# A change to a kernel

A Trainium2 kernel in raw Bass. Each change is traced through the code before it is run; then its result is given, and at the end why.

## The inputs

From the reference program:

~~~python
kernel_name = 'mk_cond_resid_d4_seqx_r4_c98ce7'
~~~

The reference program's inputs, by name, type and shape:

~~~text
x: float32 [32, 64, 1024]
itok_B_0_15: int32 [32]
itok_B_0_2: int32 [32]
itok_B_0_7: int32 [32]
L0_cond_weights: float32 [16, 64, 64]
L1_cond_W: float32 [1024, 1024]
L1_cond_lora_A: float32 [16, 1024, 16]
L1_cond_lora_B: float32 [16, 16, 1024]
L2_cond_W: float32 [1024, 1024]
L2_cond_lora_A: float32 [5, 1024, 32]
L2_cond_lora_B_w: float32 [1024, 32]
L3_cond_W: float32 [1024, 1024]
L3_cond_Wr: float32 [8, 1024]
L3_cond_A: float32 [8, 16, 1024]
L3_cond_B: float32 [8, 1024, 16]
~~~

## The kernel

This version passes the check below. Parts that the changes do not touch are left out, as marked.

~~~python
from contextlib import ExitStack
import concourse.bass as bass
from concourse import mybir
F32 = mybir.dt.float32
F32R = mybir.dt.float32r
I32 = mybir.dt.int32
U32 = mybir.dt.uint32
ALU = mybir.AluOpType
ACT = mybir.ActivationFunctionType
P = 128
BANK = 512
LANG_BIAS = 5.0
SCALE2 = 16 / 32
SCALE3 = 32.0 / 16.0
def cond_resid_kernel(nc, x, idx_adapter, idx_labeler, idx_language, w0, w1, a1, w2, a2, b2, w3, b3, out):
    B, T, D = out.shape
    _, NA, _, R1 = a1.shape
# ... lines 18 to 20 left out
    K = D // P
# ... lines 22 to 28 left out
    XC = D + EC
# ... lines 30 to 37 left out
    ACC_A = 3 * (K + 1)
    ACC_B = 3 * LORA
    def f32(ap):
        return ap.bitcast(F32)
# ... lines 42 to 50 left out
    BASE = 16512
    KH = K // 2
    HALF = 4 * KH * BANK
    X0 = BASE
# ... lines 55 to 62 left out
    def at(name, shape, dtype, offset):
        return nc.alloc_sbuf_tensor_at(name, shape, dtype, offset=offset)
    def pair(name, shape, offset):
        size = 4
        for n in shape[1:]:
            size *= n
        return at(name + "_hi", shape, F32R, offset), at(name + "_lo", shape, F32R, offset + size)
    W2S = pair("w2s", [P, K, D], X0)
    EM = pair("em", [P, K, XC], E0)
# ... lines 72 to 79 stand in the diff
    graw = [at("graw0", [P, K, F3C], F32, RAW0), at("graw1", [P, K, F3C], F32, RAW0),
            at("graw2", [P, K, XC], F32, E0)[:, :, 2 * F3C:2 * F3C + WIDTH_A[2]]]
    a2raw = at("a2raw", [P, NL, K, R2], F32, TMP0)
    B2X = pair("b2x", [P, K, SEG2], XB0)
    b1stage = [[at(f"b1stage{n}_{z}", [P, BANK], F32R, Z0 + 2048 * (2 * n + z)) for z in range(2)] for n in range(3 * LORA)]
    W1T = [pair("w1t0", [P, K, P], XA0), pair("w1t1", [P, K, P], XB0)]
    raw = [at(f"raw{n}", [P, K, P], F32, RAW0 + 4096 * n) for n in range(2)]
    tmp = at("tmp", [P, KH, P], F32, TMP0)
    TBC = at("tbc", [P, K, C3], F32, TBC0)
    KF = KH - 1
# ... lines 90 to 92 left out
    def raw_front(name):
        h, c = QUARTER[name]
        return MRF[:, :, h, c, :]
    def raw_back(name):
        h, c = QUARTER[name]
        return EF[1][:, 2 * h + c, RIGHT_COLS]
    def m_row(j, name):
        h, c = QUARTER[name]
        return MRF[:, j, h, c, :] if j < KF else raw_back(name)
    def low_front(name):
        h, c = QUARTER[name]
        return MLF[:, :, h, c, :]
# ... lines 105 to 114 stand in the diff
        return EM[z][:, TOP if name[1] == "1" else LOWER, LEFT_COLS if name[2] == "1" else RIGHT_COLS]
    def e_right(name, z, k):
        if name[0] == "t":
            return TE[int(name[1]) - 1][z][:, k, :]
        return EM[z][:, (0 if name[1] == "1" else KH) + k, LEFT_COLS if name[2] == "1" else RIGHT_COLS]
# ... lines 120 to 127 left out
    CS = [blocks_of(EM[0][:, z, RIGHT_COLS]) for z in range(2)]
# ... lines 129 to 170 left out
    b2s = small("b2s", [SEG2, D + C3], F32R)
    h1T = [small(f"h1T{s}", [2 * SEG1, P], F32R) for s in range(2)]
    at_gh = q[0]
    gh = small("gh", [P, E, R3])
    GHT = [pair("ght0", [P, P], TBC0 + 3072), [at(f"ght1_{z}", [P, P], F32R, a) for z, a in enumerate((at_gh, at_h2c))]]
    h1c = small("h1c", [P, 2 * SEG1], F32R)
# ... lines 177 to 185 stand in the diff
        return t.rearrange("p (a n) -> p a n", a=2)
    def wide(t):
        return t.rearrange("p k n -> p (k n)")
    held_p1 = at("held_p1", [P, BANK], F32, XA0)
    held_p5 = at("held_p5", [P, BANK], F32, XA0 + 4096)
    XM = [[EM[0][:, z, RIGHT_COLS] for z in range(2)], [wide(XB[z][:, 0:KH, :]) for z in range(2)]]
    with ExitStack() as ctx:
        bank = [ctx.enter_context(nc.psum_tensor(f"bank{n}", [P, BANK], F32)) for n in range(8)]
        def sem(name):
            return ctx.enter_context(nc.semaphore(name))
# ... lines 196 to 220 left out
        s_acc = sem("s_acc")
        s_acch = sem("s_acch")
        s_accl = sem("s_accl")
        s_b2st = sem("s_b2st")
        s_b1st = sem("s_b1st")
        s_bdz = sem("s_bdz")
# ... lines 227 to 231 left out
        s_b3h = sem("s_b3h")
        s_b3l = sem("s_b3l")
        s_bd = sem("s_bd")
# ... lines 235 to 244 stand in the diff
        s_rh = sem("s_rh")
        s_rl = sem("s_rl")
        s_rw = sem("s_rw")
        s_rx = sem("s_rx")
        s_rxa = sem("s_rxa")
        s_rcp = sem("s_rcp")
        s_radd = sem("s_radd")
        s_ra = sem("s_ra")
        s_rd = sem("s_rd")
        s_tf = sem("s_tf")
        s_tb = sem("s_tb")
        s_mh = sem("s_mh")
        s_ml = sem("s_ml")
# ... lines 258 to 291 left out
        NP = NB // 2
        OPS = 6
        PRODUCTS = 7
# ... lines 295 to 305 stand in the diff
        LASTR = NR - 1
        CHUNKS = (slice(BANK, D), slice(0, BANK), slice(D, XC))
        TILES = ((0, 0), (0, 1), (1, 1), (1, 0))
        BA, BB, BC, BD_, YB, RT = 0, 1, 2, 3, 4, 6
# ... lines 310 to 329 left out
        def _(sp):
# ... lines 331 to 352 left out
            def load_raw(u, src):
                sp.dma_start(raw[u][:, :, :], src).then_inc(s_raw[u], 16)
            def store_lora(r):
                dst = b1scr[r * P // R1:(r + 1) * P // R1]
                for j, cols in enumerate(CHUNKS):
                    sp.wait_ge(s_accl, ACC_A + 3 * r + j + 1)
# ... lines 359 to 369 left out
            def raw_free(j):
                sp.wait_ge(s_rsum, 4 * j + SUM["s4"])
                sp.wait_ge(s_rl, 6 * j + OPERAND["cs2"])
            for j in range(1, NR):
# ... lines 374 to 380 stand in the diff
                load_raw(b, x[b])
            sp.wait_ge(s_idx, 48)
            def index(tile, n, count):
# ... lines 384 to 399 left out
            sp.wait_ge(s_bdz, 2)
# ... lines 401 to 403 left out
            sp.wait_ge(s_rw, PRODUCTS * NR)
# ... lines 405 to 411 left out
            def load_x(p):
                for s in range(2):
                    sp.dma_start(raw[s][:, :, :], x[bass.ds(2 * p + 2 + s, 1)].rearrange("a p k t -> p (a k) t")).then_inc(s_raw[s], 16)
# ... lines 415 to 449 left out
        def _(pool):
# ... lines 451 to 455 left out
            def add_identities(items):
                for kind, n in items:
# ... lines 458 to 467 left out
                    nc.gpsimd.tensor_tensor(blk, blk, ident[:, :], ALU.add).then_inc(s_diag, 1)
            def store_b2(m):
                c = ORDER[m]
                pool.wait_ge(s_accl, (K + 1) * (m + 1))
# ... lines 472 to 477 left out
            def diagonal(b, s, free):
                pool.wait_ge(s_w0[s], 16 * b + 32 - 16 * s)
                nc.gpsimd.tensor_tensor(bdraw[s], bdraw[s], halves(ident[:, :]), ALU.add).then_inc(s_bdc, 1)
                there, spare = held(pool, 2 * b + 1), held(pool, free)
                pool.wait_ge(s_id, 2)
                above(pool, s_mix, spare)
                pool.wait_ge(s_bdc, there)
                nc.gpsimd.tensor_copy(halves(BD[s][0][:, :]), bdraw[s]).then_inc(s_bdc, 1)
                pool.wait_ge(s_bdc, 2 * b + 2)
                nc.gpsimd.tensor_tensor(halves(BD[s][1][:, :]), bdraw[s], f32(halves(BD[s][0][:, :])), ALU.subtract).then_inc(s_bd, 1)
# ... lines 488 to 492 left out
            def take(b, chosen):
# ... lines 494 to 496 left out
                for at_, n, src in chosen:
                    nc.gpsimd.tensor_copy(S[0][:, :, at_:at_ + n], src).then_inc(s_a1c, 1)
                pool.wait_ge(s_id, 2)
# ... lines 500 to 514 stand in the diff
                if which == "s1":
                    pool.wait_ge(s_diag1, 2 * j + 2)
                    if j:
                        pool.wait_ge(s_rl, OPS * (j - 1) + OPERAND["xb2"])
                    nc.gpsimd.tensor_tensor(tmp[:, :, :], a21, a22, ALU.add).then_inc(s_rsum, 1)
                elif which == "s2":
                    pool.wait_ge(s_rl, OPS * j + OPERAND["cs"])
                    nc.gpsimd.tensor_tensor(tmp[:, :, :], tmp[:, :, :], a11, ALU.subtract).then_inc(s_rsum, 1)
                elif which == "s3":
                    pool.wait_ge(s_rl, OPS * j + OPERAND["ds"])
                    nc.gpsimd.tensor_tensor(tmp[:, :, :], a12, tmp[:, :, :], ALU.subtract).then_inc(s_rsum, 1)
                else:
# ... lines 527 to 544 stand in the diff
                    pool.wait_ge(s_rl, OPS * NR)
                else:
# ... lines 547 to 578 stand in the diff
                first_sum(p + 1)
                take(2 * p + 3, choose(2 * p + 3))
                diagonal(2 * p + 2, 0, 4 * p + 2)
                diagonal(2 * p + 3, 1, 4 * p + 4)
            next_blocks(0)
            def pair_sums(p, last):
                pool.wait_ge(s_raw[0], 16 * p + 16 * (ROWS // 2 + 1))
                pool.wait_ge(s_opl, OPS * p + (2 - OPS))
                nc.gpsimd.tensor_tensor(tmp[:, :, :], tmp[:, :, :], r11, ALU.subtract).then_inc(s_sum, 1)
                pool.wait_ge(s_opl, OPS * p + (3 - OPS))
                nc.gpsimd.tensor_tensor(tmp[:, :, :], r12, tmp[:, :, :], ALU.subtract).then_inc(s_sum, 1)
                pool.wait_ge(s_opl, OPS * p + (4 - OPS))
                nc.gpsimd.tensor_tensor(r21, r11, r21, ALU.subtract).then_inc(s_sum, 1)
# ... lines 592 to 597 left out
        def _(act):
            def g_hi(n):
# ... lines 600 to 606 left out
                nc.scalar.activation(G[c][0][:, k, :], graw[c][:, k, :], ACT.Copy).then_inc(s_g3h, 1)
            def w1_hi(r):
                if r > 0:
                    act.wait_ge(s_acc, ACC_A)
                act.wait_ge(s_raw[r], 16)
                nc.scalar.activation(W1T[r][0][:, :, :], raw[r][:, :, :], ACT.Copy).then_inc(s_w1h, 1)
            act.wait_ge(s_tab, 1)
            nc.scalar.activation(ex[:, :], ex[:, :], ACT.Exp).then_inc(s_tab, 1)
            for n, (k, lo_, hi_) in enumerate(W2PIECES):
# ... lines 616 to 620 left out
                nc.scalar.activation(W2S[0][:, k, lo_:hi_], w2raw[k][:, lo_:hi_], ACT.Copy).then_inc(s_w2h, 1)
            act.wait_ge(s_b2r, 16)
            for z in range(2):
                nc.scalar.activation(B2X[z][:, :, :].rearrange("p k (m r) -> p k m r", m=4),
                                     b2raw[:, :, :].unsqueeze(2).to_broadcast([P, K, 4, R2]), ACT.Copy).then_inc(s_b2h, 1)
            n = 0
            for m, c in enumerate(ORDER):
                w = WIDTH_A[c]
                for ob in range(K + 1):
# ... lines 630 to 640 left out
                    act.wait_ge(s_acc, n + 1)
                    if ob < K:
                        nc.scalar.activation(EM[0][:, ob, COLUMN[c]:COLUMN[c] + w], bank[n % 6][:, 0:w], ACT.Copy).then_inc(s_acch, 1)
                    else:
                        nc.scalar.activation(b2stage[:, 0:w], bank[n % 6][0:SEG2, 0:w], ACT.Copy).then_inc(s_acch, 1)
                    n += 1
            def split_hi(name, part):
                dst = m_operand(name, 0) if name[0] == "b" else TH[name]
                if part == FRONT:
                    nc.scalar.activation(dst[:, 0:KF, :], raw_front(name), ACT.Copy).then_inc(s_mh, 1)
                else:
                    nc.scalar.activation(dst[:, KF, :], raw_back(name), ACT.Copy).then_inc(s_mh, 1)
            def combination_hi(name):
                act.wait_ge(s_tf, FORMED[name])
                split_hi(name, FRONT)
                act.wait_ge(s_tb, FORMED[name])
                split_hi(name, BACK)
            def plain_hi(dst, src):
                nc.scalar.activation(dst, src, ACT.Copy).then_inc(s_ph, 1)
            def lora_hi(r, j):
                act.wait_ge(s_acc, 3 * r + (ACC_A + j + 1))
# ... lines 662 to 668 stand in the diff
                act.wait_ge(s_diag1, 2 * j + 1)
                row_hi(XA[0][:, :, :], raw[0][:, :, :])
            def row_cs(j):
                act.wait_ge(s_rsum, 4 * j + SUM["s1"])
                row_hi(CS[0], tmp[:, :, :])
            def row_tables(j, h):
                act.wait_ge(s_rx, 2 * j + h + 1)
                row, src = KH * h + j, bank[RT + h]
                nc.scalar.activation(TBC[:, row, :], src[:, 0:C3], ACT.Copy).then_inc(s_rxa, 1)
                nc.scalar.activation(TBA[:, row, :], src[:, C3:EC], ACT.Copy).then_inc(s_rxa, 1)
            def row_out(j, name, src):
                nc.scalar.activation(m_row(j, name), src[:, :], ACT.Copy).then_inc(s_ra, 1)
            def row_held(j, name, dst, src):
                act.wait_ge(s_rw, PRODUCTS * j + PRODUCT[name])
                nc.scalar.activation(dst[:, :], src[:, :], ACT.Copy).then_inc(s_rcp, 1)
            def row_ds(j):
                act.wait_ge(s_rsum, 4 * j + SUM["s2"])
                if j:
                    act.wait_ge(s_rw, PRODUCTS * (j - 1) + PRODUCT["p6"])
                row_hi(DS[0], tmp[:, :, :])
            def row_xb(j):
                act.wait_ge(s_diag1, 2 * j + 2)
                if j:
                    act.wait_ge(s_rw, PRODUCTS * j)
                row_hi(XR[0][:, :, :], raw[1][:, :, :])
            def row_cs2(j):
                act.wait_ge(s_rsum, 4 * j + SUM["s4"])
                row_hi(CS[0], raw[1][:, 0:KH, :])
            def row_xb2(j):
                act.wait_ge(s_rx, 2 * j + 2)
# ... lines 699 to 715 stand in the diff
            row_ds(0)
            act.wait_ge(s_b2st, 16 * 3)
            act.wait_ge(s_cst, E + 4)
            def rows_pair_hi(j):
                if j:
                    act.wait_ge(s_rw, PRODUCTS * (j - 1) + PRODUCT["p7"])
                    row_cs(j)
                row_tables(j, 0)
                if j:
# ... lines 725 to 741 stand in the diff
                act.wait_ge(s_rw, PRODUCTS * j + PRODUCT["p2"])
                if j == 0:
                    act.wait_ge(s_b1st, 16 * 9 * LORA)
                row_out(j, "b11", bank[BA])
                if j == LASTR:
                    act.wait_ge(s_rd, LASTR)
# ... lines 748 to 754 stand in the diff
                    act.wait_ge(s_raw[0], 16 * (NR + 2))
                    plain_hi(XA[0][:, :, :], raw[0][:, :, :])
                act.wait_ge(s_rw, PRODUCTS * j + PRODUCT["p3"])
                row_out(j, "b12", bank[BD_])
            def operand_hi(dst, src):
                nc.scalar.activation(dst, src, ACT.Copy).then_inc(s_oph, 1)
# ... lines 761 to 768 left out
            def xn_hi(b, to):
                act.wait_ge(s_nar, b + 1)
                above(act, s_small, 3 * b - 2)
                nc.scalar.activation(XN[0], quarters(bank[to][:, 0:SC]), ACT.Copy).then_inc(s_xnh, 1)
            def h1_t(b, s):
                act.wait_ge(s_th, 2 * b + 1)
                nc.scalar.activation(h1T[s][:, :], bank[RT + s][0:2 * SEG1, Z1], ACT.Copy).then_inc(s_hts, 1)
            def h2_t(b, s):
                act.wait_ge(s_th, 2 * b + 2)
                nc.scalar.activation(h2T[s][:, :], bank[RT + s][0:SEG2, Z2], ACT.Copy).then_inc(s_hts, 1)
            def ght_hi(b, s):
                act.wait_ge(s_tg, b + 1)
                nc.scalar.activation(GHT[s][0][:, :], bank[RT + s][:, Z1], ACT.Copy).then_inc(s_ghh, 1)
# ... lines 782 to 784 left out
            def xm_hi(slot, src):
                nc.scalar.activation(XM[slot][0], src[:, :], ACT.Copy).then_inc(s_xmh, 1)
            def held_back(p, name, dst, src):
                act.wait_ge(s_wide, PRODUCTS * p + (PRODUCT[name] - PRODUCTS))
                nc.scalar.activation(dst[:, :], src[:, :], ACT.Copy).then_inc(s_cp, 1)
            def ost_even(p, n):
                act.wait_ge(s_y, 4 * p + n + 1)
                nc.scalar.activation(ost[n], bank[YB][:, :], ACT.Copy).then_inc(s_ya, 1)
# ... lines 793 to 814 stand in the diff
                act.wait_ge(s_nar, 2)
                act.wait_ge(s_pw, 3)
                xm_hi(0, bank[BA])
                xm_hi(1, bank[BB])
                h1_t(1, 1)
                act.wait_ge(s_b3, 16)
# ... lines 821 to 826 stand in the diff
                ght_hi(1, 1)
                act.wait_ge(s_pw, 5)
                act.wait_ge(s_mix, 1)
# ... lines 830 to 834 left out
            def pair_hi(p, last):
# ... lines 836 to 861 left out
                act.wait_ge(s_wide, made + PRODUCT["p7"])
# ... lines 863 to 866 left out
                act.wait_ge(s_wide, made + PRODUCT["p3"])
# ... lines 868 to 876 left out
                act.wait_ge(s_wide, made + PRODUCT["p4"])
# ... lines 878 to 885 left out
        def _(dve):
            V = nc.vector
            def lo(dst, src, hi, signal):
                V.tensor_tensor(dst, src, f32(hi), ALU.subtract).then_inc(signal, 1)
# ... lines 890 to 896 left out
            def language_bias():
                for e in range(E):
                    V.memset(iota[:, e:e + 1], float(e)).then_inc(s_cst, 1)
                dve.wait_ge(s_idx, 48)
                for h in range(PER):
                    ts = slice(h * T, (h + 1) * T)
                    V.tensor_copy(langf[ts, :], lang[ts, :].rearrange("p (t h) -> p h t", h=PER)[:, h, :]).then_inc(s_cst, 1)
                dve.wait_ge(s_cst, E + 2)
                V.tensor_tensor(bias[:, :, :], langf[:, :].unsqueeze(2).to_broadcast([P, NB, E]),
# ... lines 906 to 911 stand in the diff
                    g_lo(k)
                dve.wait_ge(s_w2h, n + 1)
                lo(W2S[1][:, k, lo_:hi_], w2raw[k][:, lo_:hi_], W2S[0][:, k, lo_:hi_], s_w2l)
            dve.wait_ge(s_b2h, 2)
            lo(B2X[0][:, :, R2:2 * R2], b2raw[:, :, :], B2X[0][:, :, 0:R2], s_b2l)
            V.memset(f32(B2X[1][:, :, R2:2 * R2]), 0.0).then_inc(s_b2l, 1)
            n = 0
            for m, c in enumerate(ORDER):
                w = WIDTH_A[c]
                for ob in range(K + 1):
# ... lines 922 to 929 left out
                    if m == 2 and ob == K - 1:
                        w1_lo(0)
                    dve.wait_ge(s_acch, n + 1)
                    if ob < K:
                        cols = slice(COLUMN[c], COLUMN[c] + w)
                        lo(EM[1][:, ob, cols], bank[n % 6][:, 0:w], EM[0][:, ob, cols], s_accl)
# ... lines 936 to 941 stand in the diff
                blk = raw[h][:, KH * h + j, :]
                V.tensor_tensor(blk, blk, ident[:, :], ALU.add).then_inc(s_diag1, 1)
            def lora_lo(r, j):
# ... lines 945 to 955 stand in the diff
            def split_lo(name, part):
                dst = m_operand(name, 0) if name[0] == "b" else TH[name]
                dve.wait_ge(s_mh, SPLIT_HI[name + part])
                if part == FRONT:
                    out_ = m_operand(name, 1)[:, 0:KF, :] if name[0] == "b" else low_front(name)
                    lo(out_, raw_front(name), dst[:, 0:KF, :], s_ml)
                else:
                    out_ = m_operand(name, 1)[:, KF, :] if name[0] == "b" else low_back(name)
                    lo(out_, raw_back(name), dst[:, KF, :], s_ml)
            def combination_lo(name, read_by=None):
                if read_by:
                    dve.wait_ge(s_tf, FORMED[read_by])
                split_lo(name, FRONT)
                if read_by:
                    dve.wait_ge(s_tb, FORMED[read_by])
                split_lo(name, BACK)
# ... lines 972 to 1004 stand in the diff
                if j:
                    row_lo(CS[1], tmp[:, :, :], CS[0], ops + OPERAND["cs"])
                row_lo(DS[1], tmp[:, :, :], DS[0], ops + OPERAND["ds"])
# ... lines 1008 to 1040 stand in the diff
                dve.wait_ge(s_oph, count)
                lo(dst, src, hi, s_opl)
            def left_lo(p):
                operand_lo(XA[1][:, :, :], raw[0][:, :, :], XA[0][:, :, :], OPS * p + (1 - OPS))
# ... lines 1045 to 1074 left out
            def second_low_rank(b, s, steps):
                nar = bank[RT + s]
                dve.wait_ge(s_small, 3 * b + 2)
                for h in range(PER):
                    ts, at_ = slice(h * T, (h + 1) * T), C3 + h * R2
                    steps.then(V.tensor_scalar(h2c[ts, 0:3, :], nar[ts, at_:at_ + R2].unsqueeze(1).to_broadcast([T, 3, R2]),
                                               SCALE2, None, ALU.mult))
                steps.hold()
                for h in range(PER):
                    ts, at_ = slice(h * T, (h + 1) * T), C3 + h * R2
                    V.scalar_tensor_tensor(h2c[ts, 3, :], nar[ts, at_:at_ + R2], SCALE2, f32(h2c[ts, 0, :]),
                                           ALU.mult, ALU.subtract).then_inc(s_h2c, 1)
            def route(b, s, steps):
                nar = bank[RT + s]
                dve.wait_ge(s_small, 3 * b + 3)
                steps.then(V.tensor_tensor(lg[:, :], nar[:, ER:C3], bias[:, bass.ds(b, 1), :].rearrange("p a e -> p (a e)"), ALU.add))
                logits_there, top_there = held(dve, steps.n), held(dve, b + 1)
                dve.wait_ge(s_id, 2)
                dve.wait_ge(s_dc, logits_there)
                V.max(top[:, :], lg[:, :]).then_inc(s_top, 1)
                dve.wait_ge(s_id, 2)
                dve.wait_ge(s_top, top_there)
                steps.then(V.max_index(topi[:, :], top[:, :], lg[:, :]))
                steps.hold()
                steps.then(V.tensor_copy(topf[:, :], topi[:, 0:2]))
# ... lines 1100 to 1115 left out
            def sum_p1(p):
                dve.wait_ge(s_wide, PRODUCTS * p + (PRODUCT["p6"] - PRODUCTS))
                dve.wait_ge(s_cp, 2 * p - 1)
                V.tensor_tensor(bank[BB][:, :], bank[BB][:, :], held_p1[:, :], ALU.add).then_inc(s_add, 1)
            def sum_p5(p):
                dve.wait_ge(s_add, 3 * p - 2)
                dve.wait_ge(s_cp, 2 * p)
                V.tensor_tensor(bank[BD_][:, :], bank[BB][:, :], held_p5[:, :], ALU.add).then_inc(s_add, 1)
            def sum_p7(p):
                dve.wait_ge(s_wide, PRODUCTS * p + (PRODUCT["p7"] - PRODUCTS))
                V.tensor_tensor(bank[BC][:, :], bank[BB][:, :], held_p5[:, :], ALU.add).then_inc(s_add, 1)
# ... lines 1127 to 1168 stand in the diff
                lo(B3[1][:, :], b3raw[:, :], B3[0][:, :], s_b3l)
                ght_lo(0, 0)
                route(1, 1, steps)
                gates(1, 1, steps)
                xn_lo(2, YB + 1)
# ... lines 1174 to 1179 left out
            def pair_lo(p, last, steps):
                b0, b1 = 2 * p, 2 * p + 1
                ops = OPS * p - OPS
# ... lines 1183 to 1216 left out
        def _(pe):
# ... lines 1218 to 1233 left out
            for k in range(K):
                for a, z in TERMS:
                    pe.wait_ge(s_g3l if z else s_g3h, k + 1)
                    for ob in range(OUTER):
# ... lines 1238 to 1242 left out
                        if k == K - 1 and (a, z) == TERMS[-1]:
                            ins.then_inc(s_acc, 1)
            n = OUTER
            for m, c in enumerate(ORDER):
                for ob in range(OUTER if m == 0 else 0, K + 1):
# ... lines 1248 to 1251 left out
                    pe.wait_ge(s_accl, n - 5)
                    product(bank[n % 6], ob, c, range(K)).then_inc(s_acc, 1)
                    n += 1
            def lora_rows(r):
                for j, cols in enumerate(CHUNKS):
                    if j == 0:
                        pe.wait_ge(s_w1l, r + 1)
                    if r == 0:
                        pe.wait_ge(s_accl, ACC_A if j == 2 else ACC_A - 1)
# ... lines 1261 to 1264 left out
                    ins.then_inc(s_acc, 1)
            def row_tables(j, h):
# ... lines 1267 to 1269 left out
                pe.wait_ge(s_rl, OPS * j + OPERAND["xb" if h else "xa"])
# ... lines 1271 to 1274 left out
                ins.then_inc(s_rx, 1)
# ... lines 1276 to 1279 left out
            def row_product(name):
# ... lines 1281 to 1285 left out
                ins.then_inc(s_rw, 1)
            def rows_pair(j):
                ops = OPS * j
                if j:
                    pe.wait_ge(s_ra, 2 * j - 1)
                else:
                    pe.wait_ge(s_accl, ACC_A + 3)
                row_product("p1")
                pe.wait_ge(s_rl, ops + OPERAND["cs"])
# ... lines 1295 to 1307 stand in the diff
                row_product("p2")
                pe.wait_ge(s_radd, 3 * j + 2)
                pe.wait_ge(s_rl, ops + OPERAND["cs2"])
                row_product("p7")
                pe.wait_ge(s_rl, ops + OPERAND["xb2"])
# ... lines 1313 to 1319 stand in the diff
            pe.wait_ge(s_a2l, 1)
            for r in range(LORA):
                lora_rows(r)
            row_tables(0, 0)
            for j in range(NR):
                rows_pair(j)
            def narrow(b, left, to):
                pe.wait_ge(s_sel, 4 * b + 4)
                if isinstance(b, int) and b == 0:
                    pe.wait_ge(s_s0l, 1)
# ... lines 1330 to 1465 left out
            def pair_products(p, last):
                b0, b1 = 2 * p, 2 * p + 1
                ops, sums = OPS * p - OPS, 3 * p - 3
# ... lines 1469 to 1526 left out
def lay_out(x, itok_B_0_15, itok_B_0_2, itok_B_0_7, L0_cond_weights, L1_cond_W, L1_cond_lora_A, L1_cond_lora_B,
# ... lines 1528 to 1533 left out
    D = x.shape[2]
# ... lines 1535 to 1564 left out
~~~

## The check

Each version is built for the chip and then run in the instruction-level simulator with its race detector on. The run must end, and the outputs must be finite and agree with the reference within bounds. A version can fail by a data race, a semaphore race, a deadlock, NaN or inf, wrong values, a read of memory that it has not written, or a refusal by the build. The simulator fills memory that was never written with NaN and refuses most reads of bytes that still belong to an earlier tile.

## Change 1, to the kernel above

~~~diff
--- before.py
+++ after.py
@@ -72,8 +72,10 @@
     LEFT_COLS, RIGHT_COLS, EXT = slice(0, BANK), slice(BANK, D), slice(D, XC)
     TOP, LOWER = slice(0, KH), slice(KH, K)
     EF = [at(f"ef_{z}", [P, K, XC], F32, E0 + 4 * K * XC * z) for z in range(2)]
-    TF = [at(f"tf{n + 1}", [P, KH, BANK], F32, X0 + (2 * n + 1) * HALF) for n in range(4)]
-    TE = [pair(f"te{n + 1}", [P, KH, BANK], X0 + 2 * n * HALF) for n in range(4)]
+    TER = at("te", [P, 4 * KH, D], F32R, X0)
+    TEF = at("tf", [P, 4 * KH, D], F32, X0)
+    TE = [[TER[:, KH * n:KH * (n + 1), RIGHT_COLS], TER[:, KH * n:KH * (n + 1), LEFT_COLS]] for n in range(4)]
+    TF = [TEF[:, KH * n:KH * (n + 1), LEFT_COLS] for n in range(4)]
     G2 = [at(f"g2_{z}", [P, K, XC], F32R, E0 + 4 * K * XC * z - 32) for z in range(2)]
     G = [[EM[z][:, :, F3C:2 * F3C] for z in range(2)], pair("g1", [P, K, F3C], Z0), [G2[z][:, :, 0:WIDTH_A[2]] for z in range(2)]]
     w2raw = [at(f"w2raw{k}", [P, D], F32, Z0 + 4096 * k) for k in range(K)]
@@ -105,10 +107,10 @@
     def low_back(name):
         h, c = QUARTER[name]
         return EM[1][:, 2 * h + c, RIGHT_COLS]
-    M12 = TE[0]
-    TH = dict(t1=at("t1_hi", [P, KH, BANK], F32R, X0 + 3 * HALF), t2=at("t2_hi", [P, KH, BANK], F32R, X0 + 4 * HALF),
+    M12 = pair("m12", [P, KH, BANK], X0 + 2 * HALF)
+    TH = dict(t1=at("t1_hi", [P, KH, BANK], F32R, X0 + HALF), t2=at("t2_hi", [P, KH, BANK], F32R, X0 + 4 * HALF),
               t3=at("t3_hi", [P, KH, BANK], F32R, X0 + 5 * HALF), t4=M12[0])
-    a1raw = at("a1raw", [P, NA, K, R1], F32, X0 + 2 * HALF)
+    a1raw = at("a1raw", [P, NA, K, R1], F32, X0)
     def m_operand(name, z):
         if name == "b12":
             return M12[z][:, :, :]
@@ -177,9 +179,9 @@
     assert q[0] <= X0 + 8 * HALF
     XA = W1T[0]
     XR = W1T[1]
-    XB = pair("xb", [P, K, P], X0 + HALF)
+    XB = pair("xb", [P, K, P], X0 + 3 * HALF)
     ost = [EF[0][:, 2, RIGHT_COLS], EF[0][:, 3, RIGHT_COLS],
-           at("ost2", [P, BANK], F32, X0 + HALF + 2048)[:, :], at("ost3", [P, BANK], F32, X0 + HALF + 6144)[:, :]]
+           at("ost2", [P, BANK], F32, X0 + 3 * HALF + 2048)[:, :], at("ost3", [P, BANK], F32, X0 + 3 * HALF + 6144)[:, :]]
     def quarters(t):
         return t.rearrange("p (a n) -> p a n", a=4)
     def halves(t):
@@ -235,10 +237,7 @@
         s_bdc = sem("s_bdc")
         s_s0h = sem("s_s0h")
         s_s0l = sem("s_s0l")
-        s_e1 = sem("s_e1")
-        s_e2 = sem("s_e2")
-        s_e3 = sem("s_e3")
-        s_e4 = sem("s_e4")
+        s_e = sem("s_e")
         s_eh = sem("s_eh")
         s_el = sem("s_el")
         s_rsum = sem("s_rsum")
@@ -295,11 +294,13 @@
         PRODUCT = {n: i + 1 for i, n in enumerate(("p1", "p5", "p6", "p2", "p7", "p3", "p4"))}
         OPERAND = {n: i + 1 for i, n in enumerate(("xa", "cs", "ds", "xb", "cs2", "xb2"))}
         SUM = {n: i + 1 for i, n in enumerate(("s1", "s2", "s3", "s4"))}
-        SPLIT_HI = {n: i + 1 for i, n in enumerate(("b11f", "b12f", "b21f", "b11b", "b12b", "b22f", "b21b", "b22b",
+        SPLIT_HI = {n: i + 1 for i, n in enumerate(("b11f", "b12f", "b21f", "b11b", "b22f", "b12b", "b21b", "b22b",
                                                     "t3f", "t3b", "t1f", "t1b", "t2f", "t2b", "t4f", "t4b"))}
-        SPLIT_LO = {n: i + 1 for i, n in enumerate(("b11f", "b12f", "b21f", "b11b", "b12b", "b21b", "b22f", "b22b",
+        SPLIT_LO = {n: i + 1 for i, n in enumerate(("b11f", "b12f", "b21f", "b11b", "b22f", "b12b", "b21b", "b22b",
                                                     "t3f", "t3b", "t1f", "t1b", "t2f", "t2b", "t4f", "t4b"))}
         FORMED = {n: i + 1 for i, n in enumerate(("t1", "t3", "t2", "t4"))}
+        E_STEP = {n: i + 1 for i, n in enumerate(("b12", "t1_hi", "t1", "b22", "t3", "t2", "t4_hi", "t4"))}
+        E_SPLIT = {n: i + 1 for i, n in enumerate((1, 3, 2, 4))}
         TOF = dict(t1=("b12", "b11"), t3=("b22", "b12"), t2=("b22", "t1"), t4=("b21", "t2"))
         FRONT, BACK = "f", "b"
         NR = K // 2
@@ -374,7 +375,7 @@
                 raw_free(j - 1)
                 load_raw(0, w1[LORA + j])
                 load_raw(1, w1[LORA + KH + j])
-            sp.wait_ge(s_rw, PRODUCTS * LASTR + PRODUCT["p6"])
+            sp.wait_ge(s_rw, PRODUCTS * LASTR + PRODUCT["p5"])
             sp.dma_start(a1raw[:, :, :, :], a1).then_inc(s_a1, 16)
             raw_free(LASTR)
             for b in range(2):
@@ -500,15 +501,6 @@
                 pool.wait_ge(s_a1c, there)
                 for at_, n, src in chosen:
                     nc.gpsimd.tensor_tensor(S[1][:, :, at_:at_ + n], src, f32(S[0][:, :, at_:at_ + n]), ALU.subtract).then_inc(s_sel, 1)
-            def e_part(name, z):
-                return f32(EM[z][:, TOP if name[1] == "1" else LOWER, LEFT_COLS if name[2] == "1" else RIGHT_COLS])
-            e3, e4, e2 = (TF[n][:, :, :] for n in (2, 3, 1))
-            pool.wait_ge(s_accl, ACC_A - 1)
-            nc.gpsimd.tensor_tensor(e3, e_part("b22", 0), e_part("b12", 0), ALU.subtract).then_inc(s_e3, 1)
-            pool.wait_ge(s_e3, 1)
-            nc.gpsimd.tensor_tensor(e3, e3, e_part("b22", 1), ALU.add).then_inc(s_e3, 1)
-            pool.wait_ge(s_e3, 2)
-            nc.gpsimd.tensor_tensor(e3, e3, e_part("b12", 1), ALU.subtract).then_inc(s_e3, 1)
             def row_sum(j, which):
                 a11, a12 = raw[0][:, 0:KH, :], raw[0][:, KH:K, :]
                 a21, a22 = raw[1][:, 0:KH, :], raw[1][:, KH:K, :]
@@ -527,18 +519,11 @@
                     pool.wait_ge(s_rl, OPS * j + OPERAND["xb"])
                     nc.gpsimd.tensor_tensor(a21, a11, a21, ALU.subtract).then_inc(s_rsum, 1)
             row_sum(0, "s1")
-            pool.wait_ge(s_e2, 2)
-            nc.gpsimd.tensor_tensor(e4, e_part("b21", 0), e2, ALU.subtract).then_inc(s_e4, 1)
-            pool.wait_ge(s_e4, 1)
-            nc.gpsimd.tensor_tensor(e4, e4, e_part("b21", 1), ALU.add).then_inc(s_e4, 1)
             for j in range(NR):
                 if j:
                     row_sum(j, "s1")
                 for which in ("s2", "s3", "s4"):
                     row_sum(j, which)
-            def front_sum(name):
-                a, b = TOF[name]
-                nc.gpsimd.tensor_tensor(raw_front(name), raw_front(a), raw_front(b), ALU.subtract).then_inc(s_tf, 1)
             def first_sum(p):
                 pool.wait_ge(s_raw[1], 16 * p + 16 * (ROWS // 2 + 1))
                 if isinstance(p, int) and p == 1:
@@ -547,32 +532,20 @@
                     pool.wait_ge(s_opl, OPS * p - OPS)
                 nc.gpsimd.tensor_tensor(tmp[:, :, :], raw[1][:, 0:KH, :], raw[1][:, KH:K, :], ALU.add).then_inc(s_sum, 1)
             r11, r12, r21 = raw[0][:, 0:KH, :], raw[0][:, KH:K, :], raw[1][:, 0:KH, :]
-            pool.wait_ge(s_ra, 2 * LASTR)
-            pool.wait_ge(s_rd, LASTR)
-            pool.wait_ge(s_radd, 3 * LASTR)
-            pool.wait_ge(s_ml, SPLIT_LO["b11f"])
-            front_sum("t1")
-            pool.wait_ge(s_tf, FORMED["t1"])
-            pool.wait_ge(s_ml, SPLIT_LO["b12f"])
-            front_sum("t3")
             pool.wait_ge(s_idx, 48)
-            pool.wait_ge(s_s0l, 1)
+            pool.wait_ge(s_rx, 2 * NR)
             for s in range(2):
                 nc.gpsimd.memset(bdraw[s], 0.0).then_inc(s_bdz, 1)
             pool.wait_ge(s_rxa, 4 * NR)
             pool.wait_ge(s_a1, 16)
             take(0, choose(0))
+            pool.wait_ge(s_s0l, 1)
+            pool.wait_ge(s_bdz, 2)
+            diagonal(0, 0, 0)
+            diagonal(1, 1, 0)
             pool.wait_ge(s_rw, PRODUCTS * NR)
             for s in range(2):
                 nc.gpsimd.memset(f32(b1s[s][:, D + C3:]), 0.0).then_inc(s_b1z, 1)
-            pool.wait_ge(s_bdz, 2)
-            diagonal(0, 0, 0)
-            pool.wait_ge(s_tf, FORMED["t3"])
-            pool.wait_ge(s_ml, SPLIT_LO["b22f"])
-            front_sum("t2")
-            diagonal(1, 1, 0)
-            pool.wait_ge(s_tf, FORMED["t2"])
-            front_sum("t4")
             take(1, choose(1))
             def next_blocks(p):
                 take(2 * p + 2, choose(2 * p + 2))
@@ -662,7 +635,7 @@
                 w = CHUNKS[j].stop - CHUNKS[j].start
                 nc.scalar.activation(b1stage[3 * r + j][0][:, 0:w], stage_bank(r, j)[:, 0:w], ACT.Copy).then_inc(s_acch, 1)
             def e_hi(n):
-                nc.scalar.activation(TE[n - 1][0][:, :, :], TF[n - 1][:, :, :], ACT.Copy).then_inc(s_eh, 1)
+                nc.scalar.activation(TE[n - 1][0], TF[n - 1], ACT.Copy).then_inc(s_eh, 1)
             def row_hi(dst, src):
                 nc.scalar.activation(dst, src, ACT.Copy).then_inc(s_rh, 1)
             def row_xa(j):
@@ -699,17 +672,19 @@
                 act.wait_ge(s_rsum, 4 * j + SUM["s3"])
                 row_hi(XR[0][:, 0:KH, :], tmp[:, :, :])
             w1_hi(1)
+            act.wait_ge(s_e, E_STEP["t1"])
+            e_hi(1)
             lora_hi(0, 0)
+            act.wait_ge(s_e, E_STEP["t3"])
+            e_hi(3)
+            act.wait_ge(s_e, E_STEP["t2"])
+            e_hi(2)
             lora_hi(0, 1)
-            act.wait_ge(s_e1, 3)
-            e_hi(1)
+            act.wait_ge(s_e, E_STEP["t4"])
+            e_hi(4)
             lora_hi(0, 2)
             row_xa(0)
             lora_hi(1, 0)
-            act.wait_ge(s_e2, 2)
-            e_hi(2)
-            act.wait_ge(s_e3, 3)
-            e_hi(3)
             row_cs(0)
             lora_hi(1, 1)
             lora_hi(1, 2)
@@ -725,17 +700,15 @@
                     row_ds(j)
                 row_held(j, "p1", held_p1, bank[BA])
                 row_xb(j)
-                row_held(j, "p5", held_p5, bank[BC])
                 if j == LASTR:
                     split_hi("b11", FRONT)
+                row_held(j, "p5", held_p5, bank[BC])
                 row_cs2(j)
                 if j == LASTR:
+                    act.wait_ge(s_rw, PRODUCTS * j + PRODUCT["p6"])
                     split_hi("b12", FRONT)
                 row_xb2(j)
                 row_tables(j, 1)
-                if j == 0:
-                    act.wait_ge(s_e4, 2)
-                    e_hi(4)
                 if j == LASTR:
                     act.wait_ge(s_rxa, 4 * NR)
                     nc.scalar.activation(S[0][:, :, 0:C3], TBC[:, :, :], ACT.Copy).then_inc(s_s0h, 1)
@@ -748,7 +721,7 @@
                     split_hi("b21", FRONT)
                     act.wait_ge(s_ra, 2 * LASTR + 1)
                     split_hi("b11", BACK)
-                act.wait_ge(s_radd, 3 * j + 3)
+                act.wait_ge(s_radd, 3 * j + 1)
                 if j < LASTR:
                     row_xa(j + 1)
                 else:
@@ -793,22 +766,22 @@
             def first_pair_hi():
                 for j in range(NR):
                     rows_pair_hi(j)
-                act.wait_ge(s_radd, 3 * NR)
+                act.wait_ge(s_radd, 3 * (NR - 1))
+                split_hi("b22", FRONT)
                 act.wait_ge(s_ra, 2 * NR)
                 split_hi("b12", BACK)
-                split_hi("b22", FRONT)
+                act.wait_ge(s_radd, 3 * NR)
                 act.wait_ge(s_rd, NR)
                 split_hi("b21", BACK)
                 split_hi("b22", BACK)
                 act.wait_ge(s_raw[1], 16 * (NR + 2))
                 plain_hi(CS[0], raw[1][:, 0:KH, :])
                 plain_hi(DS[0], raw[1][:, KH:K, :])
+                xn_hi(0, YB)
+                h1_t(0, 0)
                 combination_hi("t3")
-                xn_hi(0, YB)
+                h2_t(0, 0)
                 combination_hi("t1")
-                h1_t(0, 0)
-                combination_hi("t2")
-                h2_t(0, 0)
                 left_hi(1)
                 exp_of(0)
                 xn_hi(1, YB)
@@ -821,6 +794,7 @@
                 nc.scalar.activation(B3[0][:, :], b3raw[:, :], ACT.Copy).then_inc(s_b3h, 1)
                 ght_hi(0, 0)
                 h2_t(1, 1)
+                combination_hi("t2")
                 combination_hi("t4")
                 exp_of(1)
                 xn_hi(2, YB + 1)
@@ -906,6 +880,24 @@
                                 iota[:, :].unsqueeze(1).to_broadcast([P, NB, E]), ALU.is_equal).then_inc(s_cst, 1)
                 dve.wait_ge(s_cst, E + 3)
                 V.tensor_scalar(bias[:, :, :], bias[:, :, :], LANG_BIAS, None, ALU.mult).then_inc(s_cst, 1)
+            def e_part(name, z):
+                return f32(EM[z][:, TOP if name[1] == "1" else LOWER, LEFT_COLS if name[2] == "1" else RIGHT_COLS])
+            def e_sum(out_, a, b, op, after):
+                if after:
+                    dve.wait_ge(s_e, E_STEP[after])
+                V.tensor_tensor(out_, a, b, op).then_inc(s_e, 1)
+            def e_step(ob):
+                if ob == KH:
+                    dve.wait_ge(s_acc, ACC_A - 1 - KH)
+                    dve.wait_ge(s_accl, ACC_A - 1 - KH)
+                    e_sum(TF[2], e_part("b12", 0), e_part("b12", 1), ALU.add, None)
+                elif ob == KH + 1:
+                    e_sum(TF[0], TF[2], e_part("b11", 0), ALU.subtract, "b12")
+                elif ob == KH + 2:
+                    e_sum(TF[0], TF[0], e_part("b11", 1), ALU.subtract, "t1_hi")
+                elif ob == K - 1:
+                    dve.wait_ge(s_accl, ACC_A - 1)
+                    e_sum(TF[1], e_part("b22", 0), e_part("b22", 1), ALU.add, None)
             V.memset(ex[:, :], 0.0).then_inc(s_tab, 1)
             for n, (k, lo_, hi_) in enumerate(W2PIECES):
                 if lo_ == 0:
@@ -936,6 +928,8 @@
                     else:
                         mid = slice(2 * R2, 3 * R2)
                         lo(b2stage[mid, 0:w], bank[n % 6][mid, 0:w], b2stage[mid, 0:w], s_accl)
+                    if m == 2:
+                        e_step(ob)
                     n += 1
             def identity_rows(j, h):
                 dve.wait_ge(s_raw[h], 16 * (j + 2))
@@ -945,11 +939,15 @@
                 dve.wait_ge(s_acch, ACC_A + 3 * r + j + 1)
                 hi, out_ = [b1stage[3 * r + j][z][:, 0:CHUNKS[j].stop - CHUNKS[j].start] for z in range(2)]
                 lo(out_, stage_bank(r, j)[:, 0:CHUNKS[j].stop - CHUNKS[j].start], hi, s_accl)
-            def e_part(name, z):
-                return f32(EM[z][:, TOP if name[1] == "1" else LOWER, LEFT_COLS if name[2] == "1" else RIGHT_COLS])
             def e_lo(n):
-                dve.wait_ge(s_eh, n)
-                lo(TE[n - 1][1][:, :, :], TF[n - 1][:, :, :], TE[n - 1][0][:, :, :], s_el)
+                dve.wait_ge(s_eh, E_SPLIT[n])
+                lo(TE[n - 1][1], TF[n - 1], TE[n - 1][0], s_el)
+            def back_sum(name):
+                a, b = TOF[name]
+                V.tensor_tensor(raw_back(name), raw_back(a), raw_back(b), ALU.subtract).then_inc(s_tb, 1)
+            def front_sum(name):
+                a, b = TOF[name]
+                V.tensor_tensor(raw_front(name), raw_front(a), raw_front(b), ALU.subtract).then_inc(s_tf, 1)
             def row_lo(dst, src, hi, count):
                 dve.wait_ge(s_rh, count)
                 lo(dst, src, hi, s_rl)
@@ -972,33 +970,26 @@
             def plain_lo(dst, src, hi, count):
                 dve.wait_ge(s_ph, count)
                 lo(dst, src, hi, s_pl)
-            e1, e2 = TF[0][:, :, :], TF[1][:, :, :]
             dve.wait_ge(s_id, 2)
             w1_lo(1)
-            dve.wait_ge(s_accl, ACC_A - 1)
-            V.tensor_tensor(e1, e_part("b12", 0), e_part("b11", 0), ALU.subtract).then_inc(s_e1, 1)
-            dve.wait_ge(s_e1, 1)
-            V.tensor_tensor(e1, e1, e_part("b12", 1), ALU.add).then_inc(s_e1, 1)
-            dve.wait_ge(s_e1, 2)
-            V.tensor_tensor(e1, e1, e_part("b11", 1), ALU.subtract).then_inc(s_e1, 1)
+            e_sum(TF[2], TF[1], TF[2], ALU.subtract, "b22")
             identity_rows(0, 0)
+            e_sum(TF[1], TF[1], TF[0], ALU.subtract, "t1")
+            lora_lo(0, 0)
+            e_sum(TF[3], e_part("b21", 0), TF[1], ALU.subtract, "t2")
             identity_rows(0, 1)
-            lora_lo(0, 0)
-            dve.wait_ge(s_e1, 3)
-            V.tensor_tensor(e2, e_part("b22", 0), e1, ALU.subtract).then_inc(s_e2, 1)
+            e_sum(TF[3], TF[3], e_part("b21", 1), ALU.add, "t4_hi")
             lora_lo(0, 1)
-            dve.wait_ge(s_e2, 1)
-            V.tensor_tensor(e2, e2, e_part("b22", 1), ALU.add).then_inc(s_e2, 1)
+            e_lo(1)
+            e_lo(3)
             lora_lo(0, 2)
-            dve.wait_ge(s_e2, 2)
-            e_lo(1)
+            dve.wait_ge(s_e, E_STEP["t4_hi"])
+            e_lo(2)
             row_lo(XA[1][:, :, :], raw[0][:, :, :], XA[0][:, :, :], OPERAND["xa"])
             lora_lo(1, 0)
-            e_lo(3)
+            e_lo(4)
+            row_lo(CS[1], tmp[:, :, :], CS[0], OPERAND["cs"])
             lora_lo(1, 1)
-            row_lo(CS[1], tmp[:, :, :], CS[0], OPERAND["cs"])
-            dve.wait_ge(s_e4, 1)
-            e_lo(2)
             lora_lo(1, 2)
             def rows_pair_lo(j):
                 ops, made = OPS * j, PRODUCTS * j
@@ -1008,33 +999,39 @@
                 row_lo(XR[1][:, :, :], raw[1][:, :, :], XR[0][:, :, :], ops + OPERAND["xb"])
                 if j == LASTR:
                     split_lo("b11", FRONT)
+                row_lo(CS[1], raw[1][:, 0:KH, :], CS[0], ops + OPERAND["cs2"])
                 dve.wait_ge(s_rw, made + PRODUCT["p6"])
                 dve.wait_ge(s_rcp, 2 * j + 1)
                 V.tensor_tensor(bank[BB][:, :], bank[BB][:, :], held_p1[:, :], ALU.add).then_inc(s_radd, 1)
-                row_lo(CS[1], raw[1][:, 0:KH, :], CS[0], ops + OPERAND["cs2"])
                 dve.wait_ge(s_radd, 3 * j + 1)
                 dve.wait_ge(s_rcp, 2 * j + 2)
                 above(dve, s_ra, 2 * j)
                 V.tensor_tensor(bank[BD_][:, :], bank[BB][:, :], held_p5[:, :], ALU.add).then_inc(s_radd, 1)
+                if j == LASTR:
+                    split_lo("b12", FRONT)
+                    dve.wait_ge(s_ml, SPLIT_LO["b11f"])
+                    front_sum("t1")
                 row_lo(XR[1][:, 0:KH, :], tmp[:, :, :], XR[0][:, 0:KH, :], ops + OPERAND["xb2"])
                 if j == 0:
-                    e_lo(4)
                     dve.wait_ge(s_b1st, 16 * 9 * LORA)
                 if j == LASTR:
-                    split_lo("b12", FRONT)
                     dve.wait_ge(s_s0h, 1)
                     lo(S[1][:, :, 0:C3], TBC[:, :, :], S[0][:, :, 0:C3], s_s0l)
-                    split_lo("b21", FRONT)
+                    dve.wait_ge(s_ml, SPLIT_LO["b12f"])
+                    dve.wait_ge(s_tf, FORMED["t1"])
+                    front_sum("t3")
                 dve.wait_ge(s_rw, made + PRODUCT["p7"])
                 V.tensor_tensor(m_row(j, "b22"), bank[BB][:, :], held_p5[:, :], ALU.add).then_inc(s_radd, 1)
                 if j < LASTR:
                     identity_rows(j + 1, 0)
                     identity_rows(j + 1, 1)
+                    dve.wait_ge(s_radd, 3 * j + 3)
                     row_lo(XA[1][:, :, :], raw[0][:, :, :], XA[0][:, :, :], ops + OPS + OPERAND["xa"])
                 else:
+                    split_lo("b21", FRONT)
                     split_lo("b11", BACK)
+                    dve.wait_ge(s_radd, 3 * NR)
                     plain_lo(XA[1][:, :, :], raw[0][:, :, :], XA[0][:, :, :], 1)
-                    split_lo("b12", BACK)
                 dve.wait_ge(s_rw, made + PRODUCT["p4"])
                 V.tensor_copy(m_row(j, "b21"), bank[BB][:, :]).then_inc(s_rd, 1)
             def operand_lo(dst, src, hi, count):
@@ -1127,42 +1124,43 @@
             def ost_odd(p, n):
                 dve.wait_ge(s_y, 4 * p + n + 1)
                 V.tensor_copy(ost[n], bank[YB + 1][:, :]).then_inc(s_yd, 1)
-            def back_sum(name):
-                a, b = TOF[name]
-                V.tensor_tensor(raw_back(name), raw_back(a), raw_back(b), ALU.subtract).then_inc(s_tb, 1)
             def first_pair_lo(steps):
                 for j in range(NR):
                     rows_pair_lo(j)
-                dve.wait_ge(s_ra, 2 * NR)
-                split_lo("b21", BACK)
                 split_lo("b22", FRONT)
+                split_lo("b12", BACK)
                 dve.wait_ge(s_ml, SPLIT_LO["b12b"])
                 back_sum("t1")
+                split_lo("b21", BACK)
                 split_lo("b22", BACK)
-                dve.wait_ge(s_tb, FORMED["t1"])
-                back_sum("t3")
+                dve.wait_ge(s_tf, FORMED["t3"])
+                dve.wait_ge(s_ml, SPLIT_LO["b22b"])
+                front_sum("t2")
                 plain_lo(CS[1], raw[1][:, 0:KH, :], CS[0], 2)
                 plain_lo(DS[1], raw[1][:, KH:K, :], DS[0], 3)
-                dve.wait_ge(s_ml, SPLIT_LO["b22b"])
-                dve.wait_ge(s_tb, FORMED["t3"])
-                back_sum("t2")
                 V.memset(f32(h1c[:, :]), 0.0).then_inc(s_z, 1)
-                dve.wait_ge(s_tb, FORMED["t2"])
-                back_sum("t4")
                 xn_lo(0, YB)
                 dve.wait_ge(s_z, 1)
                 dve.wait_ge(s_cst, E + 4)
                 first_low_rank(0, 0, steps)
+                dve.wait_ge(s_tf, FORMED["t2"])
+                front_sum("t4")
+                dve.wait_ge(s_tb, FORMED["t1"])
+                back_sum("t3")
+                second_low_rank(0, 0, steps)
                 combination_lo("t3")
-                second_low_rank(0, 0, steps)
+                dve.wait_ge(s_tb, FORMED["t3"])
+                back_sum("t2")
+                route(0, 0, steps)
+                dve.wait_ge(s_tb, FORMED["t2"])
+                back_sum("t4")
                 combination_lo("t1", "t2")
-                route(0, 0, steps)
                 left_lo(1)
                 xn_lo(1, YB)
                 gates(0, 0, steps)
                 first_low_rank(1, 1, steps)
+                second_low_rank(1, 1, steps)
                 combination_lo("t2", "t4")
-                second_low_rank(1, 1, steps)
                 xm_lo(0, bank[BA], 1)
                 xm_lo(1, bank[BB], 2)
                 dve.wait_ge(s_b3h, 1)
@@ -1295,13 +1293,13 @@
                 if j:
                     pe.wait_ge(s_rcp, 2 * j)
                 else:
-                    pe.wait_ge(s_el, 1)
+                    pe.wait_ge(s_el, E_SPLIT[1])
                 row_product("p5")
                 pe.wait_ge(s_rl, ops + OPERAND["ds"])
                 if j:
                     pe.wait_ge(s_rd, j)
                 else:
-                    pe.wait_ge(s_el, 3)
+                    pe.wait_ge(s_el, E_SPLIT[2])
                 row_product("p6")
                 row_tables(j, 1)
                 pe.wait_ge(s_rcp, 2 * j + 1)
@@ -1313,7 +1311,7 @@
                 row_product("p3")
                 pe.wait_ge(s_radd, 3 * j + 3)
                 if j == 0:
-                    pe.wait_ge(s_el, 4)
+                    pe.wait_ge(s_el, E_SPLIT[4])
                 row_product("p4")
                 if j < LASTR:
                     row_tables(j + 1, 0)
~~~

### Trace

1. Hunks in order.
- TE/TF become slices of two 64 KiB views, TER and TEF, at X0.
- M12, t1_hi and a1raw move inside X0.
- XB, ost2 and ost3 move with M12's low half.
- Four semaphores become `s_e`.
- SPLIT_HI and SPLIT_LO are reordered; E_STEP and E_SPLIT are new.
- The a1 load waits for p5 instead of p6.
- Pool loses the e sums and front sums, and its diagonal blocks move earlier.
- ACT reorders its e_hi, split and combination calls and loosens one `s_radd` wait.
- DVE gains `e_step`, all e sums, `front_sum` and `back_sum`.
- PE indexes `s_el` through E_SPLIT.

2. Sizes. The quarters fit D = 1024, K = 8, KH = 4, NR = 4, LASTR = KF = 3, ACC_A = 27, HALF = 8192 bytes. W2S high is rows 0-7 of TER (4096 bytes each) and W2S low is rows 8-15. TF[n] is columns 0:512 of rows 4n..4n+3; TE[n] high is columns 512:1024 of the same rows. TE[n] low is TF[n]'s own bytes.

3. Does TF overwrite W2S while PE still reads it? TF covers only the left columns, which the output blocks ob 0..3 should use; `product` itself is left out. `dve.wait_ge(s_acc, ACC_A - 1 - KH)` is 22: products 0..21, ending with m = 2, ob = 3. The first TF write stands after it and later e writes follow on DVE. TE high needs the right columns: ACT's `w1_hi(1)` waits `s_acc` 27 before `e_hi(1)`. Both halves are free in time.

4. Are the EM parts there? At ob = 4, `s_accl` 22 covers all top rows in every chunk. At ob = 7, `s_accl` 26 covers ob 7. So b12, b11, b22 and b21 are complete before they are read.

5. E values and counts. Issue order is b12 (1), t1_hi (2), t1 (3), b22 (4), t3 (5), t2 (6), t4_hi (7), t4 (8). Results: b12-b11, b22-b12, b22-t1, b21-t2, which is TOF. Each read-after-write has its wait: t3 waits 4, t4_hi waits 6, t4 waits 7. For t2, `"t1"` gives 3, yet it reads b22's sum, step 4. The preceding t3 instruction on the same queue already waited for 4, so that read is ordered.

6. t2 writes TF[1], which t3 read just before (step 5), and its wait is only 3. Can the write overtake the read? The Trainium skill's Vector page says VectorE is a strict FIFO whose next op does not start until the pipe empties, and measures stale data for read-after-write only. An identity instruction also lies between. A detector that demands a semaphore for this write-after-read would object; nothing printed settles that. It stays the main doubt.

7. In-place low halves. `e_lo(n)` writes the bytes that `e_hi(n)` read. ACT issues 1, 3, 2, 4 and `E_SPLIT` matches; DVE issues 1, 3, 2, 4. TF[0]'s last other reader is t2, awaited by t4_hi at 6; TF[1]'s is t4_hi, awaited explicitly. PE waits 1 before p5, 3 before p6 (which covers t3 for p7), 4 before p4.

8. Opening deadlock? ACT: e_hi(1) on 3, lora_hi(0,0), e_hi(3) on 5, e_hi(2) on 6, lora_hi(0,1), e_hi(4) on 8. DVE emits steps 5 and 6 around lora_lo(0,0), then 7 and 8 before lora_lo(0,1). Neither side waits for something behind it. CS in EM's b12 rows is written by ACT after it has waited for 8, so e reads are over.

9. Pool's removed e wait stood before `row_sum(0, "s1")`, which writes tmp over a2raw. It now waits `s_diag1` 2. DVE issues both identities after its `s_accl` 26 wait, so this count comes later than the old one. The a2raw reads are in lines left out.

10. New X0 places. a1raw at X0 waits p5 of j = 3, the last read of TE[0]; the next buffer is still one HALF above it. M12 high is TE[1] rows 4-5: ACT's new p6 wait guards it. M12 low is rows 6-7: DVE has waited p6 before `split_lo("b12", FRONT)`. t1_hi comes after p5. XB keeps its old overlap with M12's low half.

11. Splits. ACT's order is b11f, b12f, b21f, b11b, b22f, b12b, b21b, b22b, then t3, t1, t2, t4. DVE's is the same, and both dictionaries agree. Early b11f overwrites the b11 operand after p1, since row_held p1 stands before it. b22f waits `s_radd` 9, the value after j = 2, which completes the front rows 0..2; ACT has passed p3 by then.

12. Loosened wait, `s_radd` 3j+1. row_xa writes XA high, which holds held_p1; the first sum has read it. held_p5 lies at XA0+4096, in XA low, and DVE now waits 3j+3 (or 3*NR) before writing that. PE's reads of XA are over at p2, awaited earlier. Trips j = 0, 1, 2 need counts 1, 4, 7 on ACT and 3, 6, 9 on DVE; they close.

13. Row cycle at j = 3. DVE's cs2 needs ACT's row_cs2, after p5 and pool's s4; s4 needs xb low, already issued. ACT's p6 wait needs ds low and rd 3. DVE's b12f needs ACT past p6. xb2, s0h, p7, radd 12, b21f (after p2), plain_lo, p4 follow. No cycle.

14. Front and back sums on DVE. t1 waits b11f's low split, t3 waits b12f's and `s_tf` 1, t2 waits `s_tf` 2 and b22b, t4 waits `s_tf` 3. Back sums run t1, t3, t2, t4 with their waits. Inputs written by ACT arrive through `s_mh`.

15. Narrow chain. ACT does xn_hi(0), h1_t(0), then t3, which needs back t3; DVE issues that before second_low_rank(0). h2_t(0) follows before t1, and DVE's route(0) lies before combination_lo("t1"). For t2, ACT now stands after `s_pw` 3 and h2_t(1,1); DVE does second_low_rank(1) before t2's low part, so ACT is fed. Whether PE's first three products use t2 is in lines left out; t3 and t1 precede t2 in the split order.

16. Pool's diagonals now precede the rw wait. Where BD and bdraw lie is left out; `s_rx` 2*NR and `s_s0l` guard them on the page.

17. Weighing. No certain fault was found. The riskiest new access is the TF write over W2S, closed by `dve.wait_ge(s_acc, ACC_A - 1 - KH)`. What remains is t2's write-after-read on one queue, and the unseen BD placement, either of which would be a race. The forecast is a pass.

Verdict before the run: it passes the check (chance of passing: 70 in 100).

### Result

The version passed the check.

## Why change 1 passed

A near version deadlocked:

~~~text
DeadlockException: Deadlock detected!
simulate(): machine quiescent with 32 timeline(s) still parked — deadlock:
  core 0 I-1973: parked on SemWait { wait: SyncWait { sync_type: semaphore, id: 176, ant_name: Some("s_tb"), wait_mode: sem_ge_imm, wait_value: Some(2), wait_reg: None }, receive_overhead_ns: 8 }
  core 0 I-2552: parked on SemWait { wait: SyncWait { sync_type: semaphore, id: 189, ant_name: Some("s_xnh"), wait_mode: sem_ge_imm, wait_value: Some(1), wait_reg: None }, receive_overhead_ns: 7 }
[cut]
~~~

From that version to this one:

~~~diff
--- before.py
+++ after.py
@@ -778,10 +778,9 @@
                 plain_hi(CS[0], raw[1][:, 0:KH, :])
                 plain_hi(DS[0], raw[1][:, KH:K, :])
+                xn_hi(0, YB)
+                h1_t(0, 0)
                 combination_hi("t3")
-                xn_hi(0, YB)
+                h2_t(0, 0)
                 combination_hi("t1")
-                h1_t(0, 0)
-                combination_hi("t2")
-                h2_t(0, 0)
                 left_hi(1)
                 exp_of(0)
@@ -796,4 +795,5 @@
                 ght_hi(0, 0)
                 h2_t(1, 1)
+                combination_hi("t2")
                 combination_hi("t4")
                 exp_of(1)
~~~

The near version broke at the hand-off between ACT and DVE at the start of the narrow chain. DVE issues `xn_lo(0, YB)` before `back_sum("t3")`, and that back sum is the increment that takes `s_tb` to 2 (`FORMED["t3"]`). ACT's `combination_hi("t3")` waits for that 2.

The near version put `combination_hi("t3")` ahead of `xn_hi(0, YB)`, whose activation increments `s_xnh`. Its message shows both sides: I-1973 parked on `s_tb` at 2, I-2552 parked on `s_xnh` at 1. The message names no engines; the first is likely ACT's wait and the second DVE's in `xn_lo`. Each stands ahead of the increment the other needs.

Here `xn_hi(0, YB)` and `h1_t(0, 0)` come first. So DVE passes `xn_lo` and the first low-rank step and issues `back_sum("t3")` before `second_low_rank(0, 0, steps)`. `h2_t(0, 0)` then precedes t1, and t2 moves past `h2_t(1, 1)`; whether those two moves, or that of `h1_t(0, 0)`, are needed separately was not run.

The rule comes from the code and the message: on two in-order queues, a wait must not stand ahead of the increment that the other queue needs first.

On a chip. No chip run of this version is shown, and a pass in the simulator leaves that open.

The trace in hindsight. The forecast was right. Step 15 decided it: it put `xn_hi(0)` and `h1_t(0)` before t3 on ACT and the back t3 before `second_low_rank(0)` on DVE. It did not state that `xn_lo(0, YB)` stands before `back_sum("t3")` and needs `s_xnh` 1, the half of the cycle that the near version hit; step 17 named another risk.

Step 8 is false in "DVE emits steps 5 and 6 around lora_lo(0,0)": `s_e` steps 5 (t3) and 6 (t2) both come before `lora_lo(0, 0)`. Its no-deadlock conclusion stands.

Step 1 is false where it says that DVE gains all e sums and `back_sum`: `back_sum` and the e1 and e2 sums were on DVE already, and only the e3 and e4 sums and `front_sum` come over from Pool. Step 6 credits the strict FIFO to the Vector page; the skill states it on the TensorE and PSUM pages, and the Vector page adds that a next op that is not held starts earlier.

The pass settles, for the simulator only, step 6's doubt over t2's write and step 16's over BD. Steps 3, 15 and 16 rested partly on left-out lines.

When sums move onto, or later within, a queue that also waits on a handshake with another engine, list both queues in order and check that no wait precedes an increment its partner needs first, before it can make the increment waited for. Here that meant `xn_hi(0, YB)` before `combination_hi("t3")`, because `xn_lo(0, YB)` precedes `back_sum("t3")`.
